# A change to a kernel

A Trainium2 kernel in raw Bass. Each change is traced through the code before it is run; then its result is given, and at the end why.

## The inputs

From the reference program:

~~~python
kernel_name = 'mk_gnn_resnorm_d4_gnn_r32_4c6b42'
~~~

The reference program's inputs, by name, type and shape:

~~~text
x: float32 [3125, 256]
src: int32 [50000]
dst: int32 [50000]
edge_type_3: int32 [50000]
edge_weight: float32 [50000]
L0_gnn_W: float32 [256, 256]
L0_gnn_b: float32 [256]
L0_gnn_mag_w: float32 [1, 256]
L0_gnn_mag_b: float32 [1]
L0_gnn_attn_w: float32 [1, 512]
L1_gnn_Win: float32 [256, 256]
L1_gnn_b_in: float32 [256]
L1_gnn_Wq: float32 [3, 256, 256]
L1_gnn_bq: float32 [3, 256]
L1_gnn_Wk: float32 [3, 256, 256]
L1_gnn_bk: float32 [3, 256]
L1_gnn_Wv: float32 [3, 256, 256]
L1_gnn_bv: float32 [3, 256]
L1_gnn_Eemb: float32 [3, 3, 256]
L1_gnn_Wo: float32 [3, 256, 256]
L1_gnn_bo: float32 [3, 256]
L1_gnn_ln_g: float32 [3, 256]
L1_gnn_ln_b: float32 [3, 256]
L1_gnn_W1: float32 [256, 256]
L1_gnn_b1: float32 [256]
L1_gnn_W2: float32 [256, 256]
L1_gnn_b2: float32 [256]
L2_gnn_W: float32 [256, 256]
L2_gnn_att_src: float32 [8, 32]
L2_gnn_att_dst: float32 [8, 32]
L2_gnn_bias: float32 [256]
L2_gnn_gamma: float32 [256]
L2_gnn_beta: float32 [256]
~~~

## The kernel

This version passes the check below. Parts that the changes do not touch are left out, as marked.

~~~python
from contextlib import ExitStack, contextmanager
import concourse.bass as bass
from concourse import mybir
ALU = mybir.AluOpType
ACT = mybir.ActivationFunctionType
AX = mybir.AxisListType
F32 = mybir.dt.float32
BF16 = mybir.dt.bfloat16
I32 = mybir.dt.int32
P = 128
N, D, E = 3125, 256, 50000
NT = -(-N // P)
NP = NT * P
LASTN = N - (NT - 1) * P
RT = 392
BT = 4
KEYPAD = NP - 1
LO = 64
NBS = 16
SB = NP // NBS
TS = 592
QB = 4
NQ = TS // QB
NBD = 32
DB = NP // NBD
TD = 496
GT = 16
RING, ROWS, LAG = 11, 8, 6
HROW, SPLITS = D + 12, 3
# ... lines 30 to 34 left out
CS = 64
HS, HL = CS // 2, 5
CB = 4
# ... lines 38 to 53 left out
    def link(ins):
        count[0] += 1
        ins.then_inc(sem, 1)
        eng.wait_ge(sem, count[0])
    return link
def constants(nc, K, dram):
    with phase(nc, "const", "iota memset chain load eye last") as (block, s):
        @block.gpsimd
        def _(pool):
# ... lines 63 to 74 left out
            pool.affine_select(out=K["ident"][:, :], in_=K["ident"][:, :], compare_op=ALU.not_equal, fill=1.0,
                               base=0, pattern=[[-1, P]], channel_multiplier=1).then_inc(s["eye"], 1)
            pool.affine_select(out=K["earlier"][:, :], in_=K["earlier"][:, :], compare_op=ALU.is_gt, fill=0.0,
                               base=0, pattern=[[-1, P]], channel_multiplier=1).then_inc(s["eye"], 1)
            pool.affine_select(out=K["later"][:, :], in_=K["later"][:, :], compare_op=ALU.is_gt, fill=0.0,
                               base=0, pattern=[[1, P]], channel_multiplier=-1).then_inc(s["eye"], 1)
        @block.sync
        def _(sp):
# ... lines 83 to 88 left out
            full = E // RT
# ... lines 90 to 99 left out
            dve.tensor_copy(K["row"][:, :], K["i_row"][:, :]).then_inc(s["chain"], 1)
# ... lines 101 to 105 left out
    def link(ins):
        count[0] += 1
        assert count[0] <= per
        ins.then_inc(sem, 1)
        eng.wait_ge(sem, i * per + count[0])
    return link
def sort_prepare(dve, K, B, s):
    W, T, SB, TG, full = B["W"], B["T"], B["SB"], B["TG"], [P, RT]
    i_t, blk, place, placei, rawrec, padrec, here, run = (B[n] for n in
                                                          ("i_t", "blk", "place", "placei", "rawrec", "padrec", "here", "run"))
    cnt, til, til_i, tcol, bt, bti, junk, ps_o, ps_n = (B[n] for n in
                                                        ("cnt", "til", "til_i", "tcol", "bt", "bti", "junk", "ps_o", "ps_n"))
    link = linker(dve, s["chain"])
# ... lines 119 to 147 left out
        link(dve.scalar_tensor_tensor(out=junk[:, g % 2, :], in0=til[:, 1, :], scalar=tcol[:, g:g + 1],
                                      in1=K["ones"][:, 0:1].broadcast_to([P, SB]), op0=ALU.is_le, op1=ALU.mult,
                                      accum_out=bt[:, g:g + 1]))
# ... lines 151 to 188 left out
def scatter(pool, rec, placei, rawrec, sc, top=None):
# ... lines 190 to 201 left out
    for q in range(2):
        pool.wait_ge(sc[q], 128 * ((RT // 8 + 1 - q) // 2))
def sort_tables(nc, K, tag, T, W, rec, oth, kl, trow, pairs, mtab=None, ohtab=None):
    TG, NQ, FULL = -(-T // P), T // QB, T // P
    with ExitStack() as ctx:
        def sb(name, shape, dt=F32):
            return ctx.enter_context(nc.sbuf_tensor(f"{tag}_{name}", shape, dt))
# ... lines 209 to 214 left out
        with phase(nc, tag + "c", "load kl turned cp kb st0 st1 done rowf") as (block, s):
            st = [s["st0"], s["st1"]]
            @block.sync
            def _(sp):
                sp.dma_start(recs[:, :, :].rearrange("p j c -> p (j c)"),
                             rec.rearrange("(p j) c -> p (j c)", p=P)).then_inc(s["load"], 16)
# ... lines 221 to 230 left out
                else:
                    for n in range(W + 1):
# ... lines 233 to 235 left out
                        sp.dma_start(ohtab[n:n + 1, FULL * P * P:T * P].rearrange("a (t e) -> (a t) e", e=P),
                                     ohr[0:T - FULL * P, n % 2, FULL, :]).then_inc(st[n % 2], 16)
# ... lines 238 to 240 left out
            def _(dve):
                if mtab is None:
                    four = trow[:, :].rearrange("p (a b) -> p a b", b=4)
                    dve.tensor_scalar(pairs[:, :], four[:, :, 3], 8, None, ALU.logical_shift_left).then_inc(s["rowf"], 1)
                    for u in (2, 1, 0):
                        dve.wait_ge(s["rowf"], 5 - 2 * u)
                        dve.tensor_tensor(pairs[:, :], pairs[:, :], four[:, :, u], ALU.bitwise_or).then_inc(s["rowf"], 1)
# ... lines 248 to 264 left out
                for g in range(TG):
                    w = min(P, T - g * P)
                    dve.wait_ge(s["turned"], g + 1)
# ... lines 268 to 271 left out
                if mtab is not None:
                    for g in range(TG):
                        w = min(P, T - g * P)
                        ins = dve.tensor_tensor(kb[0:w, 0, g, :], kT[0:w, g, :], kT[0:w, g, :], ALU.mult)
                    ins.then_inc(s["kb"], 1)
                else:
                    for n in range(W + 1):
                        if n >= 2:
                            dve.wait_ge(st[n % 2], 32 * (n // 2))
                        dve.tensor_scalar(ohr[:, n % 2, :, :], kT[:, :, :], float(n) if n < W else 0.0, None,
                                          ALU.is_equal if n < W else ALU.is_lt).then_inc(s["kb"], 1)
            @block.tensor
            def _(pe):
                pe.wait_ge(s["kl"], 1)
                for g in range(TG):
                    w = min(P, T - g * P)
                    pe.transpose(ps_k[g][0:w, :], kl[:, g * P:g * P + w], K["ident"][:, :]).then_inc(s["turned"], 1)
def type_counts(nc, K, cnttab):
    NH, W3, NB, full = NP // LO, TYPES * LO, RT // BT, [P, RT]
    with ExitStack() as ctx:
        def sb(name, shape, dt=F32):
            return ctx.enter_context(nc.sbuf_tensor(f"tc_{name}", shape, dt))
# ... lines 294 to 298 left out
        with phase(nc, "tc", "chain hot cnt hist st") as (block, s):
            @block.vector
            def _(dve):
# ... lines 302 to 308 left out
                with dve.Fori(0, NB // 2) as i:
                    for par in range(2):
                        j = i * (2 * BT) + par * BT
                        dve.wait_ge(s["cnt"], i * 2 + par + 1)
                        dve.tensor_tensor(oh_hi[:, par], K["row"][:, 0:NH].unsqueeze(1).broadcast_to([P, BT, NH]),
                                          hi[:, bass.ds(j, BT)].unsqueeze(2).broadcast_to([P, BT, NH]),
                                          ALU.is_equal).then_inc(s["hot"], 1)
                        dve.tensor_tensor(oh_lo[:, par], K["row"][:, 0:W3].unsqueeze(1).broadcast_to([P, BT, W3]),
                                          tlo[:, bass.ds(j, BT)].unsqueeze(2).broadcast_to([P, BT, W3]),
                                          ALU.is_equal).then_inc(s["hot"], 1)
# ... lines 319 to 321 left out
            def _(pe):
                pe.sem_inc(s["cnt"], 2)
                pe.matmul(ps_h[0:NH, 0:W3], K["zero"][:, 0:NH], K["zero"][:, 0:W3], start=True, stop=False,
                          skip_group_check=True)
                with pe.Fori(0, NB // 2) as i:
                    for par in range(2):
                        pe.wait_ge(s["hot"], i * 4 + par * 2 + 2)
# ... lines 329 to 338 left out
def rotation_place(dve, K, B, s):
    rec, none, place, act_f, a, b, c, half_pi, tot, nbi, nbf, placei, batches = (B[n] for n in "rec none place act_f a b c half_pi tot nbi nbf placei batches".split())
    link = linker(dve, s["chain"])
# ... lines 342 to 346 left out
    link(dve.scalar_tensor_tensor(out=b[:, :], in0=a[:, :], scalar=-PI2_A, in1=K["raw_w"][:, :],
                                  op0=ALU.mult, op1=ALU.add))
    link(dve.scalar_tensor_tensor(out=a[:, :], in0=a[:, :], scalar=-PI2_B, in1=b[:, :],
                                  op0=ALU.mult, op1=ALU.add))
# ... lines 351 to 357 left out
    link(dve.scalar_tensor_tensor(out=rec[:, :, 2], in0=b[:, :], scalar=-2.0, in1=b[:, :],
                                  op0=ALU.mult, op1=ALU.mult))
    link(dve.scalar_tensor_tensor(out=rec[:, :, 3], in0=b[:, :], scalar=2.0, in1=c[:, :],
                                  op0=ALU.mult, op1=ALU.mult))
    link(dve.tensor_tensor(a[:, :], rec[:, :, 0], rec[:, :, 1], ALU.min))
# ... lines 363 to 365 left out
    dve.tensor_copy(tot[:, 0:1], place[:, RT - 1:RT]).then_inc(s["pads"], 1)
    dve.wait_ge(s["mm"], 1)
    link(dve.tensor_scalar(place[:, :], place[:, :], B["ps_y"][:, 0:1], -1.0 - 2.0 * P * RT, ALU.add, ALU.add))
    link(dve.tensor_tensor(place[:, :], place[:, :], act_f[:, :], ALU.mult))
    link(dve.tensor_scalar(place[:, :], place[:, :], 2.0 * P * RT, None, ALU.add))
    dve.tensor_copy(placei[:, :], place[:, :]).then_inc(s["placed"], 1)
    link(dve.tensor_scalar(nbi[:, 0:1], B["ps_y"][0:1, 1:2], float(2 * CS * CB - 1), None, ALU.add))
    link(dve.tensor_scalar(nbi[:, 1:2], nbi[:, 0:1], (2 * CS * CB).bit_length() - 1, None, ALU.logical_shift_right))
    link(dve.tensor_copy(nbf[:, 0:1], nbi[:, 1:2]))
    link(dve.tensor_scalar(nbf[:, 1:2], nbf[:, 0:1], 1.0, None, ALU.max))
    link(dve.tensor_copy(batches[:, :], nbf[:, 1:2]))
    dve.sem_inc(s["nb"], 1)
def rotation_angles(act, K, B, s):
    a, b, c, half_pi = (B[n] for n in "a b c half_pi".split())
    act.wait_ge(s["sin"], 1)
    act.activation(b[:, :], a[:, :], ACT.Sin, scale=0.5).then_inc(s["sins"], 1)
    act.wait_ge(s["sin"], 2)
    act.activation(c[:, :], c[:, :], ACT.Sin, bias=half_pi[:, 0:1], scale=-0.5).then_inc(s["sins"], 1)
def rotation_count(pe, K, B, s):
    tot, ps_y = (B[n] for n in "tot ps_y".split())
    pe.wait_ge(s["pads"], 2)
    pe.matmul(ps_y[:, 0:1], K["later"][:, :], tot[:, 0:1], start=True, stop=True, skip_group_check=True)
    pe.matmul(ps_y[:, 1:2], K["ones"][:, :], tot[:, 0:1], start=True, stop=True,
              skip_group_check=True).then_inc(s["mm"], 1)
def rotation_blank(sp, K, B, s):
    none, c, steps = (B[n] for n in "none c steps".split())
    sp.wait_ge(s["pads"], 1)
    for half in range(2):
        sp.dma_start(steps[0:P * RT].rearrange("(p h j) c -> p h (j c)", p=P, h=2)[:, half, :],
                     none[:, :, :].rearrange("p j c -> p (j c)")).then_inc(s["padst"], 16)
# ... lines 396 to 416 stand in the diff
    link(dve.tensor_scalar(kc[:, 2:3], kc[:, 0:1], HL, 1, ALU.logical_shift_right, ALU.bitwise_and))
    link(dve.tensor_copy(rc[:, 0:1], kc[:, 2:3]))
# ... lines 419 to 441 stand in the diff
        I, J, C1, SN = (rec2[:, :, q] for q in range(4))
        link(dve.tensor_tensor(w[:, 0, :], J, I, ALU.subtract))
        link(dve.scalar_tensor_tensor(out=w[:, 1, :], in0=w[:, 0, :], scalar=rc[:, 0:1], in1=I,
                                      op0=ALU.mult, op1=ALU.add))
        link(dve.scalar_tensor_tensor(out=w[:, 2, :], in0=w[:, 0, :], scalar=rc[:, 0:1], in1=J,
                                      op0=ALU.mult, op1=ALU.subtract))
        link(dve.tensor_scalar(oth[:, :], w[:, 2, :], -1.0, float(D - 1), ALU.mult, ALU.min))
        link(dve.tensor_scalar(own[:, h, :], w[:, 1, :], float(D - 1), None, ALU.min))
        link(dve.tensor_scalar(w[:, 3, :], w[:, 0, :], 0.0, rc[:, 0:1], ALU.not_equal, ALU.max))
        link(dve.scalar_tensor_tensor(out=w[:, 4, :], in0=w[:, 1, :], scalar=float(D), in1=w[:, 3, :],
                                      op0=ALU.is_lt, op1=ALU.mult))
        link(dve.tensor_tensor(alpha[:, :], w[:, 4, :], C1, ALU.mult))
        link(dve.scalar_tensor_tensor(out=beta[:, :], in0=SN, scalar=rc[:, 1:2], in1=w[:, 4, :],
# ... lines 455 to 485 stand in the diff
    dve.sem_inc(s["free"], 1)
# ... lines 487 to 546 stand in the diff
        pe.wait_ge(s["ms"], k * CB + c + 1)
# ... lines 548 to 559 stand in the diff
    n = pe.value_load(batches[0:1, 0:1], min_val=1, max_val=NCB // 2)
    pe.wait_ge(s["init"], 1)
    both = M[:, :, :].rearrange("p q n -> p (q n)")
    pe.matmul(ps_m[:, :, :].rearrange("p q n -> p (q n)"), K["ident"][:, :], both, start=True, stop=True,
# ... lines 564 to 604 stand in the diff
                    mm = pe.matmul(ps_R[c // 2][:, c % 2, q, :], Bm[:, h, c, q * P:(q + 1) * P], TF[:, c, :],
                                   start=True, stop=True, skip_group_check=True)
# ... lines 607 to 635 stand in the diff
            ins.then_inc(s["rs"], 1)
    for c in range(CB):
        kept(n * 2, c)
def rotation_fetch(sp, K, B, s):
    rec2, batches, steps = (B[n] for n in "rec2 batches steps".split())
    def fetch(b):
        sp.wait_ge(s["free"], b + 1)
        for g in range(2):
            for r in range(2):
                at = g * CS + r * HS
                sp.dma_start(rec2[at:at + HS, :, :],
                             steps[bass.ds(b * (CS * CB), CS * CB), :].rearrange("(c g k) f -> g k c f", g=2, k=HS)[g]
                             ).then_inc(s["rec"], 16)
    sp.wait_ge(s["nb"], 1)
    n = sp.value_load(batches[0:1, 0:1], min_val=1, max_val=NCB // 2)
    sp.wait_ge(s["listed"], 1)
    fetch(0)
    with sp.Fori(0, n) as i:
        for h in range(2):
            fetch(i * 2 + h + 1)
def order_and_rotate(nc, K, by_target, by_source, steps, batches, M):
    with ExitStack() as ctx:
        def sb(name, shape, dt=F32):
# ... lines 659 to 677 stand in the diff
        sorts = []
        for i, given in enumerate((by_target, by_source)):
            W, T = given["W"], given["T"]
            SB, TG = NP // W, -(-T // P)
            q = given["tag"]
            sorts.append(dict(
                given, **temps, SB=SB, TG=TG, placei=sb(q + "placei", full, I32), rawrec=sb(q + "rawrec", [P, RT, 2], I32),
                padrec=sb(q + "padrec", [P, T, 2], I32), cnt=sb(q + "cnt", [P, SB]), til=sb(q + "til", [P, 4, SB]),
# ... lines 686 to 694 stand in the diff
        with phase(nc, "or", names, K["marks"]) as (block, s):
            sems = [{n: s[f"{q['tag']}_{n}"] for n in each.split()} for q in sorts]
            sc = K["marks"]
# ... lines 698 to 704 stand in the diff
                pool.wait_ge(s["placed"], 1)
                scatter(pool, steps, B["placei"], B["rec"], sc[0:2], P * RT - 1)
                pool.sem_inc(s["listed"], 1)
                for q, t, pair in zip(sorts, sems, (sc[2:4], sc[4:6])):
                    pool.wait_ge(t["padst"], 16)
                    pool.wait_ge(t["placed"], 1)
                    scatter(pool, q["rec"], q["placei"], q["rawrec"], pair)
            @block.sync
            def _(sp):
                rotation_blank(sp, K, B, s)
                for q, t in zip(sorts, sems):
                    sort_store(sp, q, t)
                rotation_fetch(sp, K, B, s)
                for t in sems:
                    sp.wait_ge(t["row"], 16)
            @block.vector
            def _(dve):
                rotation_place(dve, K, B, s)
                for q, t in zip(sorts, sems):
                    sort_prepare(dve, K, q, t)
# ... lines 725 to 736 left out
def segment_sums(nc, tag, K, H, W, htab, adtab, estab, blocks, quads, ohtab, oth, kl, accT, selftab):
    HC = max(1, H // 4)
    H4 = H // HC
    M = H4 * NBD
# ... lines 741 to 747 left out
    with ExitStack() as ctx:
        def sb(name, shape, dt=F32):
            return ctx.enter_context(nc.sbuf_tensor(f"{tag}_{name}", shape, dt))
        def pb(name, shape):
            return ctx.enter_context(nc.psum_tensor(f"{tag}_{name}", shape, F32))
# ... lines 753 to 761 left out
        own, far = sb("own", [P, H]), sb("far", [P, 2])
        adp = sb("adp", [P, SPLITS, HC, TD], BF16) if S2 > 1 else None
        with ExitStack() as cp:
# ... lines 765 to 770 left out
            with phase(nc, tag + "p", "bt load bto adb esb mm cp btx consts") as (block, s):
# ... lines 772 to 781 left out
                def _(dve):
# ... lines 783 to 786 left out
                    dve.tensor_reduce(sel[:, :], K["ident"][:, :].rearrange("p (h n) -> p n h", n=NBD), AX.X,
                                      ALU.add).then_inc(s["btx"], 1)
                    link(dve.tensor_reduce(quad4[:, :], K["ident"][:, :].rearrange("p (h n) -> p h n", n=NBD), AX.X, ALU.add))
                    dve.wait_ge(s["btx"], 4)
                    dve.tensor_copy(quad[:, :].rearrange("p (h n) -> p h n", n=NBD),
                                    quad4[:, :].unsqueeze(2).broadcast_to([P, 4, NBD])).then_inc(s["btx"], 1)
                    link(dve.tensor_reduce(own[96:128, :], K["ident"][96:128, ROW0:ROW0 + SPLITS * H]
                                           .rearrange("p (s h) -> p h s", h=H), AX.X, ALU.add))
                    link(dve.tensor_scalar(far[:, 0:1], K["ident"][:, PAD:PAD + 1], -FAR, None, ALU.mult))
                    link(dve.tensor_scalar(far[:, 1:2], K["ident"][:, PAD:PAD + 1], FAR, None, ALU.mult))
# ... lines 797 to 807 left out
                    dve.tensor_scalar(bto[:, :], btx[0:DB, 1:1 + TD], K["col"][0:DB, :], None, ALU.is_equal).then_inc(s["bto"], 1)
# ... lines 809 to 829 left out
                def _(act):
                    for c in range(HC if estab is not None else 0):
                        act.wait_ge(s["mm"], HC + c + 1)
                        act.activation(est[0:M, c, :], ps_p[HC + c][0:M, 0:TD], ACT.Copy).then_inc(s["esb"], 1)
        cm = ctx.enter_context(ExitStack())
        sm = lambda name, shape, dt=F32: cm.enter_context(nc.sbuf_tensor(f"{tag}_{name}", shape, dt))
        pm = lambda name, shape: cm.enter_context(nc.psum_tensor(f"{tag}_{name}", shape, F32))
# ... lines 837 to 839 left out
        R = sm("R", [P, 2, GT, C], BF16)
# ... lines 841 to 845 left out
        B = sm("B", [P, 2, SPLITS, S2, HC, GT], BF16)
# ... lines 847 to 856 left out
        ps_y = pm("psy", [P, 3, NBD])
        with ExitStack() as rs:
            rings = [rs.enter_context(nc.semaphore(f"{tag}_ring{r}")) for r in range(RING)]
            names = ("zero clear turn row ctl peak group A adst drop keep spread sel R scale D dc lx dx exd hot E agg take grow "
                     + " ".join(f"oh{r}" for r in range(ROWS)))
            with phase(nc, tag + "m", names, rings) as (block, s):
# ... lines 863 to 891 left out
                def _(act):
                    act.wait_ge(s["zero"], 1)
                    for g in range(2 if S2 > 1 else 0):
                        act.activation(B[0:M, g, :, 0], adp[0:M, :, :, g * GT:(g + 1) * GT],
                                       ACT.Copy).then_inc(s["adst"], 1)
                    for st in range(STEPS):
# ... lines 898 to 903 left out
                        if st % PER == 1 and st >= PER + 1 and st // PER - 1 < NG:
# ... lines 905 to 908 left out
                            for lo, hi in ((0, 64), (64, 96)):
                                ins = act.activation(R[lo:hi, g % 2].rearrange("p t (q h) -> p h q t", h=H4),
# ... lines 911 to 935 left out
                def _(pe):
# ... lines 937 to 942 left out
                    for st in range(STEPS):
                        c, b = st - LAG, st - 1
                        if st < NBT:
# ... lines 946 to 948 left out
                            for u in range(4):
                                tr = pe.matmul(ps_t[ROW0:ROW0 + SPLITS * H, u, :], hg[:, st % RING, u, D:W].bitcast(BF16)[:, 0:SPLITS * H],
# ... lines 951 to 970 left out
                        if st % PER == 1 and st >= PER + 1 and st // PER - 1 < NG:
# ... lines 972 to 977 left out
                            for h in range(H4):
                                for n in range(SPLITS):
                                    mm = pe.matmul(ps_x[n * NBD:(n + 1) * NBD, h].rearrange("p s c t -> p (s c t)"),
                                                   K["identb"][0:M, h * NBD:(h + 1) * NBD],
                                                   B[0:M, g % 2, n].rearrange("p s c t -> p (s c t)"), start=True, stop=True,
                                                   skip_group_check=True)
                            mm.then_inc(s["sel"], 1)
                        if 0 <= c - 2 < NBT:
# ... lines 986 to 989 left out
                            for u in range(4):
# ... lines 991 to 996 left out
                                mm = pe.matmul(ps_g[e % 2][0:H, u, 2, :], exd[:, e % 3, u, :],
                                               hot[:, e // PER % 2, (e % PER) * 4 + u, :], start=True, stop=True,
                                               skip_group_check=True)
                            mm.then_inc(s["agg"], 1)
                            if (e + 1) % PER == 0 and (e + 1) // PER < NG:
# ... lines 1002 to 1005 left out
                                if H > 1:
                                    pe.matmul(ps_y[:, 0:2, :].rearrange("p v n -> p (v n)"), quad[:, :],
                                              spread[:, g % 2].rearrange("p c n -> p (c n)"), start=True, stop=True,
                                              skip_group_check=True)
# ... lines 1010 to 1017 left out
                def _(dve):
# ... lines 1019 to 1035 left out
                    for st in range(STEPS):
# ... lines 1037 to 1043 left out
                        if 0 <= f < NBT:
                            four = dve.value_load(quads[0:1, f:f + 1], min_val=0, max_val=2 ** 31 - 1)
                            at = [((four >> (8 * u) if u else four) & 255).with_bounds(min_val=0, max_val=DB - 1) for u in range(4)]
# ... lines 1047 to 1078 left out
                                dve.tensor_tensor(hot[:, g % 2], K["row"][:, 0:NBD].unsqueeze(1).broadcast_to([P, GT, NBD]),
                                                  kl[:, g * GT:(g + 1) * GT].unsqueeze(2).broadcast_to([P, GT, NBD]),
                                                  ALU.is_equal).then_inc(s["hot"], 1)
# ... lines 1082 to 1134 left out
        if selftab is not None:
            TQ, NQ4 = 124, TD // 124
            with ExitStack() as cf:
# ... lines 1138 to 1143 left out
                ps_f = [cf.enter_context(nc.psum_tensor(f"{tag}_psf{i}", [P, HC, P], F32)) for i in range(4)]
                ps_k = cf.enter_context(nc.psum_tensor(f"{tag}_psk", [P, 512], F32))
                with phase(nc, tag + "f", "load turn pT chain mm sw ex st") as (block, s):
# ... lines 1147 to 1159 left out
                    def _(pe):
                        for q in range(NQ4):
                            for k in range(HC):
                                tr = pe.transpose(ps_f[q][0:TQ, k, :], peaks[:, k, q * TQ:(q + 1) * TQ], K["ident"][:, :])
# ... lines 1164 to 1182 left out
                            ins = dve.tensor_scalar(lastT[:, q, :], K["row"][0:TQ, 0:DB], bc[:, 0, q:q + 1], bc[:, 2, q:q + 1],
                                                    ALU.is_equal, ALU.mult)
# ... lines 1185 to 1196 left out
def sums_to_nodes(nc, tag, K, H, accT, acc, htab, Hd, selftab, selfs):
    with ExitStack() as ctx:
        ps = [ctx.enter_context(nc.psum_tensor(f"{tag}_psb{i}", [P, 512], F32)) for i in range(4)]
# ... lines 1200 to 1222 left out
def project(nc, tag, K, src, w, dst, C=D, bias=None, entry=ACT.Copy):
    with ExitStack() as ctx:
        xT = ctx.enter_context(nc.sbuf_tensor(f"{tag}_xT", [P, 3, 2, P], F32))
        ps_x = [ctx.enter_context(nc.psum_tensor(f"{tag}_psx{i}", [P, 2, P], F32)) for i in range(2)]
        ps_o = [ctx.enter_context(nc.psum_tensor(f"{tag}_pso{i}", [P, 512], F32)) for i in range(4)]
# ... lines 1228 to 1230 left out
                def turn(t):
                    if t >= 2:
                        pe.wait_ge(s["xT"], t - 1)
                    for k in range(2):
                        tr = pe.transpose(ps_x[t % 2][:, k, :], src[:, t, k * P:(k + 1) * P], K["ident"][:, :])
                    tr.then_inc(s["turn"], 1)
# ... lines 1237 to 1279 left out
                link(dve.tensor_scalar(co[:, 0:1], K["ident"][:, 0:1], -FAR, None, ALU.mult))
                link(dve.tensor_scalar(co[:, 1:2], K["ident"][:, 1:2], 2.0 * FAR, None, ALU.mult))
                link(dve.tensor_scalar(co[:, 2:3], K["ident"][:, 2:3], -FAR, None, ALU.mult))
# ... lines 1283 to 1290 left out
        def sb(name, shape, dt=F32):
            return ctx.enter_context(nc.sbuf_tensor(f"at_{name}", shape, dt))
        def pb(name, shape):
            return ctx.enter_context(nc.psum_tensor(f"at_{name}", shape, F32))
# ... lines 1295 to 1335 left out
                def turn(t):
                    if t >= 2:
                        pe.wait_ge(s["xT"], t - 1)
                    for k in range(2):
                        tr = pe.transpose(ps_x[t % 2][:, k, :], Hd[:, t, k * P:(k + 1) * P], K["ident"][:, :])
                    tr.then_inc(s["turn"], 1)
# ... lines 1342 to 1383 left out
def edge_attention(nc, K, kvtab, qtab, mtab, oth, kl, pairs, kv, acc):
    G, R = HEADS1, 4
    HN = G * NBS
    with ExitStack() as ctx:
        def sb(name, shape, dt=F32):
            return ctx.enter_context(nc.sbuf_tensor(f"ea_{name}", shape, dt))
        def pb(name, shape):
            return ctx.enter_context(nc.psum_tensor(f"ea_{name}", shape, F32))
# ... lines 1392 to 1442 left out
                def turn(b, i, r, later):
                    pe.wait_ge(kv_s[r], i * (16 * QB) + 16 * QB)
                    if later:
                        pe.wait_ge(s["kT"], b)
                    for u in range(QB):
                        for k in range(2):
                            tr = pe.transpose(ps_t[:, u, k, :], kv[:, r, u, k * P:(k + 1) * P], K["ident"][:, :])
                    tr.then_inc(s["turn"], 1)
# ... lines 1451 to 1567 left out
                dve.tensor_tensor(hot[:, :, :], K["row"][:, 0:NBS].unsqueeze(1).broadcast_to([P, TS, NBS]),
                                  kl[:, :].unsqueeze(2).broadcast_to([P, TS, NBS]), ALU.is_equal).then_inc(s["hot"], 1)
# ... lines 1570 to 1582 left out
        def sb(name, shape, dt=F32):
            return ctx.enter_context(nc.sbuf_tensor(f"au_{name}", shape, dt))
        def pb(name, shape):
            return ctx.enter_context(nc.psum_tensor(f"au_{name}", shape, F32))
# ... lines 1587 to 1592 left out
        ps_m = [pb(f"psm{i}", [P, D]) for i in range(4)]
        ps_y = pb("psy", [P, D])
# ... lines 1595 to 1721 left out
    st, X = K["st"], K["X"][:, :, :]
# ... lines 1723 to 1765 left out
def dense(nc, tag, K, src, w, b, dst, entry=ACT.Copy):
# ... lines 1767 to 1769 left out
def type_rows(nc, K):
    with nc.psum_tensor("ps_ty", [P, 512], F32) as ps, phase(nc, "ty", "mm cp") as (block, s):
# ... lines 1772 to 1781 left out
    st, X = K["st"], K["X"][:, :, :]
# ... lines 1783 to 1821 left out
    st, X = K["st"], K["X"][:, :, :]
# ... lines 1823 to 1861 left out
        def sb(name, shape, dt=F32):
            return ctx.enter_context(nc.sbuf_tensor(name, shape, dt))
        def scratch(name, shape, dt=F32):
            return nc.dram_tensor(name, shape, dt, kind="Internal").ap()
        K = dict(
            marks=[ctx.enter_context(nc.semaphore(f"mark{i}")) for i in range(6)],
            rings=[ctx.enter_context(nc.semaphore(f"ring{i}")) for i in range(4)], mrow=sb("mrow", [P, NBS * NBS], BF16),
            X=sb("X", [P, NT, D]), st=sb("st", [P, 4, NT]),
            ident=sb("ident", [P, P]), identb=sb("identb", [P, P], BF16), earlier=sb("earlier", [P, P]), ones=sb("ones", [P, P]), zero=sb("zero", [P, D + LO], BF16), later=sb("later", [P, P]),
            col=sb("col", [P, 1]), row=sb("row", [P, 2 * P]),
        )
        rows = lambda w: w.rearrange("(k p) n -> p k n", p=P)
# ... lines 1874 to 2000 left out
~~~

## The check

Each version is built for the chip and then run in the instruction-level simulator with its race detector on. The run must end, and the outputs must be finite and agree with the reference within bounds. A version can fail by a data race, a semaphore race, a deadlock, NaN or inf, wrong values, a read of memory that it has not written, or a refusal by the build. The simulator fills memory that was never written with NaN and refuses most reads of bytes that still belong to an earlier tile.

## Change 1, to the kernel above

~~~diff
--- before.py
+++ after.py
@@ -396,21 +396,19 @@
     sp.dma_start(steps[P * RT:P * RT + CS * CB].rearrange("(p j) c -> p (j c)", p=P),
                  none[:, 0:CS * CB // P, :].rearrange("p j c -> p (j c)")).then_inc(s["padst"], 16)
 def rotation_masks(dve, K, B, s):
-    LV = (CS - 1).bit_length()
     ki, kc, kf, kcf, mask, maskT, rc, Y, M = (B[n] for n in "ki kc kf kcf mask maskT rc Y M".split())
     link = linker(dve, s["chain2"])
     dve.wait_ge(s["iota"], 2)
     link(dve.tensor_scalar(kc[:, 1:2], kc[:, 0:1], HS - 1, None, ALU.bitwise_and))
-    link(dve.tensor_scalar(kc[:, 2:3], kc[:, 0:1], 1, HS, ALU.logical_shift_right, ALU.bitwise_and))
-    link(dve.tensor_tensor(kc[:, 1:2], kc[:, 1:2], kc[:, 2:3], ALU.bitwise_or))
-    for v in range(LV):
-        link(dve.tensor_scalar(ki[:, 1, :], ki[:, 0, :], CS - 1, v, ALU.bitwise_and, ALU.logical_shift_right))
+    for v in range(HL):
+        link(dve.tensor_scalar(ki[:, 1, :], ki[:, 0, :], HS - 1, v, ALU.bitwise_and, ALU.logical_shift_right))
         link(dve.tensor_copy(kf[:, :], ki[:, 1, :]))
         link(dve.tensor_scalar(kc[:, 2:3], kc[:, 1:2], v, None, ALU.logical_shift_right))
         link(dve.tensor_scalar(kc[:, 3:4], kc[:, 2:3], 1, None, ALU.bitwise_and))
         link(dve.tensor_copy(kcf[:, 0:2], kc[:, 2:4]))
-        link(dve.tensor_scalar(kcf[:, 2:3], kcf[:, 0:1], -1.0, None, ALU.add))
-        link(dve.tensor_scalar(mask[:, v, :], kf[:, :], kcf[:, 2:3], kcf[:, 1:2], ALU.is_equal, ALU.mult))
+        if v == 0:
+            link(dve.tensor_scalar(kcf[:, 2:3], kcf[:, 0:1], -1.0, None, ALU.add))
+            link(dve.tensor_scalar(mask[:, :], kf[:, :], kcf[:, 2:3], kcf[:, 1:2], ALU.is_equal, ALU.mult))
         link(dve.tensor_scalar(kcf[:, 2:3], kcf[:, 0:1], 1.0, None, ALU.add))
         link(dve.tensor_scalar(kcf[:, 3:4], kcf[:, 1:2], -1.0, 1.0, ALU.mult, ALU.add))
         link(dve.tensor_scalar(maskT[:, v, :], kf[:, :], kcf[:, 2:3], kcf[:, 3:4], ALU.is_equal, ALU.mult))
@@ -419,23 +417,21 @@
     for g in range(2):
         at = slice(g * CS, (g + 1) * CS)
         link(dve.tensor_copy(B["eye"][at, :], K["ident"][at, at]))
-    link(dve.memset(B["V"][:, :, :, :].rearrange("p c k n -> p (c k n)"), 0.0))
     link(dve.memset(B["TF"][:, :, :].rearrange("p c n -> p (c n)"), 0.0))
     link(dve.tensor_scalar(rc[:, 1:2], rc[:, 0:1], 2.0, -1.0, ALU.mult, ALU.add))
     for q in range(2):
         link(dve.tensor_scalar(Y[:, :], K["row"][:, :], float(-q * P), None, ALU.add))
         link(dve.tensor_scalar(M[:, q, :], Y[:, :], K["col"][:, 0:1], None, ALU.is_equal))
     link(dve.memset(B["R"][:, :, :, :].rearrange("p c q n -> p (c q n)"), 0.0))
-    link(dve.memset(B["S"][:, :, :].rearrange("p c n -> p (c n)"), 0.0))
+    link(dve.memset(B["S"][:, 1].rearrange("p c n -> p (c n)"), 0.0))
     dve.sem_inc(s["S"], 1)
     dve.sem_inc(s["init"], 1)
 def rotation_vector(dve, K, B, s):
-    LV = (CS - 1).bit_length()
-    NCH = 9 + 2 * (2 * CB + 1) + 7
+    NCH = 9 + 8 + 2 + 3 + 9
     mask, maskT, rc, rec2, w, own, oth, alpha, beta, la, lb = (B[n] for n in
                                                                "mask maskT rc rec2 w own oth alpha beta la lb".split())
-    Lm, Am, Bm, Bx, S, T, TF, Y, ps_r, ps_a, ps_w, ps_y, batches = (B[n] for n in
-                                                                    "Lm Am Bm Bx S T TF Y ps_r ps_a ps_w ps_y batches".split())
+    Am, Bm, Bx, S, T, TF, Y, ps_r, ps_a, ps_w, ps_y, batches = (B[n] for n in
+                                                                "Am Bm Bx S T TF Y ps_r ps_a ps_w ps_y batches".split())
     early, late = slice(0, CS), slice(CS, 2 * CS)
     def parameters(link, b, h):
         dve.wait_ge(s["rec"], b * 64 + 64)
@@ -455,31 +451,41 @@
                                       op0=ALU.mult, op1=ALU.mult))
         dve.sem_inc(s["free"], 1)
         dve.sem_inc(s["par"], 1)
-    def rights(link, h):
-        for c in range(CB):
+    def rights(link, h, cs, last):
+        for c in cs:
             link(dve.tensor_scalar(Bm[:, h, c, :], K["row"][:, :], own[:, h, c:c + 1], alpha[:, c:c + 1],
                                    ALU.is_equal, ALU.mult))
             link(dve.tensor_scalar(Bx[:, c, :], K["row"][:, :], oth[:, c:c + 1], beta[:, c:c + 1],
                                    ALU.is_equal, ALU.mult))
-        link(dve.tensor_tensor(Bm[:, h], Bm[:, h], Bx[:, :, :], ALU.add))
-    def lefts(link, b, h):
-        dve.wait_ge(s["row"], b + 1)
-        for c in range(CB):
-            link(dve.tensor_scalar(la[:, c, :], ps_r[:, c, :], own[:, h, c:c + 1], alpha[:, c:c + 1],
+        if last:
+            link(dve.tensor_tensor(Bm[:, h], Bm[:, h], Bx[:, :, :], ALU.add))
+    def lefts(link, h, cs):
+        for c in cs:
+            link(dve.tensor_scalar(la[:, h, c, :], ps_r[:, c, :], own[:, h, c:c + 1], alpha[:, c:c + 1],
                                    ALU.is_equal, ALU.mult))
             link(dve.tensor_scalar(lb[:, c, :], ps_r[:, c, :], oth[:, c:c + 1], beta[:, c:c + 1],
                                    ALU.is_equal, ALU.mult))
-        link(dve.tensor_tensor(la[:, :, :], la[:, :, :], lb[:, :, :], ALU.add))
+    def joined(link, h):
+        link(dve.tensor_tensor(la[:, h], la[:, h], lb[:, :, :], ALU.add))
         dve.sem_inc(s["l"], 1)
-    def levels(link, h):
-        for c in range(CB):
-            ins = dve.tensor_tensor(Lm[:, h, c], la[:, c, :].unsqueeze(1).broadcast_to([P, LV, P]), mask[:, :, :], ALU.mult)
+        for at in (early, late):
+            ins = dve.tensor_tensor(T[at, h, :, 0, :], la[at, h, :, at],
+                                    mask[at, :].unsqueeze(1).broadcast_to([CS, CB, CS]), ALU.mult)
         link(ins)
     def turned(link, b, h):
         dve.wait_ge(s["turn"], b + 1)
-        for c in range(CB):
-            ins = dve.tensor_tensor(Am[:, h, c], ps_a[:, c, :].unsqueeze(1).broadcast_to([P, LV, P]), maskT[:, :, :], ALU.mult)
+        link(dve.tensor_tensor(T[:, h, :, 1, :], ps_a[:, :, :],
+                               maskT[:, 0, :].unsqueeze(1).broadcast_to([P, CB, CS]), ALU.mult))
+        link(dve.tensor_tensor(T[:, h].rearrange("p c k n -> p (c k) n"), T[:, h].rearrange("p c k n -> p (c k) n"),
+                               B["eye"][:, :].unsqueeze(1).broadcast_to([P, 2 * CB, CS]), ALU.add))
+        for v in range(1, HL):
+            ins = dve.tensor_tensor(Am[:, v - 1], ps_a[:, :, :],
+                                    maskT[:, v, :].unsqueeze(1).broadcast_to([P, CB, CS]), ALU.mult)
         link(ins)
+        dve.sem_inc(s["ti"], 1)
+    def added(b, h, v):
+        dve.wait_ge(s["w"], b * HL + v)
+        dve.tensor_tensor(T[:, h], ps_w[:, :, :, :], T[:, h], ALU.add).then_inc(s["tt"], 1)
     def copied(k, c):
         dve.wait_ge(s["y"], k * CB + c + 1)
         dve.tensor_copy(Y[:, :], ps_y[:, :]).then_inc(s["ys"], 1)
@@ -487,60 +493,81 @@
     n = dve.value_load(batches[0:1, 0:1], min_val=1, max_val=NCB // 2)
     link = linker(dve, s["chain4"])
     parameters(link, 0, 0)
-    rights(link, 0)
-    lefts(link, 0, 0)
-    levels(link, 0)
+    dve.wait_ge(s["row"], 1)
+    lefts(link, 0, range(CB))
+    joined(link, 0)
     turned(link, 0, 0)
+    rights(link, 0, range(CB), True)
+    added(0, 0, 1)
     with dve.Fori(0, n) as i:
         for h in range(2):
             b = i * 2 + h
+            g = 1 - h
             link = loop_linker(dve, s["chain3"], b, NCH)
+            parameters(link, b + 1, g)
+            copied(b, 0)
+            dve.tensor_tensor(S[:, h], K["row"][:, :].unsqueeze(1).broadcast_to([P, CB, D]),
+                              own[:, h, :].unsqueeze(2).broadcast_to([P, CB, D]), ALU.is_equal).then_inc(s["S"], 1)
+            dve.wait_ge(s["tt"], b * 3 + 1)
+            added(b, h, 2)
             dve.wait_ge(s["r"], b + 1)
-            for kind, left in ((0, Lm), (1, Am)):
-                for at in (early, late):
-                    ins = dve.tensor_tensor(T[at, :, kind, :], left[at, h, :, 0, at],
-                                            B["eye"][at, :].unsqueeze(1).broadcast_to([CS, CB, CS]), ALU.add)
-                    if kind == 0 or at == early:
-                        link(ins)
-            ins.then_inc(s["tt"], 1)
-            for v in range(1, HL):
-                copied(b, v - 1)
-                if v == 1:
-                    parameters(link, b + 1, 1 - h)
-                if v == 2:
-                    rights(link, 1 - h)
-                if v == 3:
-                    lefts(link, b + 1, 1 - h)
-                if v == 4:
-                    levels(link, 1 - h)
-                dve.wait_ge(s["w"], b * HL + v)
-                dve.wait_ge(s["tt"], b * HL + v)
-                dve.tensor_tensor(T[:, :, :, :], ps_w[:, :, :, :], T[:, :, :, :], ALU.add).then_inc(s["tt"], 1)
-            dve.wait_ge(s["tt"], b * HL + HL)
-            link(dve.tensor_copy(TF[early, :, early], T[early, :, 1, :]))
-            link(dve.tensor_copy(TF[late, :, late], T[late, :, 1, :]))
-            dve.sem_inc(s["tz"], 1)
-            turned(link, b + 1, 1 - h)
-            dve.wait_ge(s["m"], b * CB + CB)
-            dve.tensor_tensor(S[:, :, :], K["row"][:, :].unsqueeze(1).broadcast_to([P, CB, D]),
-                              own[:, h, :].unsqueeze(2).broadcast_to([P, CB, D]), ALU.is_equal).then_inc(s["S"], 1)
+            dve.wait_ge(s["row"], b + 2)
+            lefts(link, g, (0, 1))
+            copied(b, 1)
+            lefts(link, g, (2, 3))
+            dve.wait_ge(s["tt"], b * 3 + 2)
+            added(b, h, 3)
+            joined(link, g)
+            copied(b, 2)
+            rights(link, g, (0, 1), False)
+            dve.wait_ge(s["tt"], b * 3 + 3)
+            dve.wait_ge(s["w"], b * HL + 4)
+            dve.tensor_tensor(TF[late, :, late], ps_w[late, :, 1, :], T[late, h, :, 1, :], ALU.add).then_inc(s["tl"], 1)
+            dve.tensor_tensor(T[early, h, :, 0, :], ps_w[early, :, 0, :], T[early, h, :, 0, :], ALU.add).then_inc(s["te"], 1)
+            dve.tensor_tensor(TF[early, :, early], ps_w[early, :, 1, :], T[early, h, :, 1, :], ALU.add).then_inc(s["tz"], 1)
+            turned(link, b + 1, g)
+            copied(b, 3)
+            rights(link, g, (2, 3), False)
+            added(b + 1, g, 1)
+            rights(link, g, (), True)
     for c in range(CB):
         copied(n * 2, c)
 def rotation_tensor(pe, K, B, s):
-    own, la, Lm, Am, Bm, S, T, TF, V, VX, R, Y = (B[n] for n in "own la Lm Am Bm S T TF V VX R Y".split())
+    own, la, Am, Bm, S, T, TF, X, VX, R, Y = (B[n] for n in "own la Am Bm S T TF X VX R Y".split())
     ps_m, ps_r, ps_a, ps_v, ps_w, ps_R, ps_y, M, batches = (B[n] for n in
                                                             "ps_m ps_r ps_a ps_v ps_w ps_R ps_y M batches".split())
+    early, late = slice(0, CS), slice(CS, 2 * CS)
     def rows(b, h):
         pe.wait_ge(s["par"], b + 1)
         for c in range(CB):
             mm = pe.matmul(ps_r[:, c, :], own[:, h, c:c + 1].broadcast_to([P, P]), K["ident"][:, :],
                            start=True, stop=True, skip_group_check=True)
         mm.then_inc(s["row"], 1)
-    def turn(b):
+    def turn(b, h):
         pe.wait_ge(s["l"], b + 1)
+        pe.sem_inc(s["turns"], 1)
         for c in range(CB):
-            tr = pe.transpose(ps_a[:, c, :], la[:, c, :], K["ident"][:, :])
-        tr.then_inc(s["turn"], 1)
+            for at in (early, late):
+                mm = pe.matmul(ps_a[at, c, :], la[at, h, c, at], K["ident"][at, at], start=True, stop=True,
+                               skip_group_check=True)
+        mm.then_inc(s["turn"], 1)
+    def level(h, v):
+        pe.sem_inc(s["turns"], 1)
+        for c in range(CB):
+            for at in (early, late):
+                mm = pe.matmul(ps_v[at, c, :], Am[at, v - 1, c, :], T[at, h, c, 0, :], start=True, stop=True,
+                               skip_group_check=True)
+        mm.then_inc(s["v"], 1)
+    def closed(h):
+        pe.sem_inc(s["turns"], 1)
+        for c in range(CB):
+            for at in (early, late):
+                pe.matmul(ps_w[at, c, 0, :], T[at, h, c, 1, :], X[at, c, :], start=True, stop=True, skip_group_check=True)
+        for c in range(CB):
+            for at in (early, late):
+                mm = pe.matmul(ps_w[at, c, 1, :], X[at, c, :], T[at, h, c, 1, :], start=True, stop=True,
+                               skip_group_check=True)
+        mm.then_inc(s["w"], 1)
     def ahead(k, c):
         if c == 0:
             pe.wait_ge(s["rs"], k + 1)
@@ -548,12 +575,12 @@
         for q in range(2):
             mm = pe.matmul(ps_y[:, :], R[:, c, q, :], M[:, q, :], start=(q == 0), stop=(q == 1))
         mm.then_inc(s["y"], 1)
-    def applied(k, c):
+    def applied(k, g, c):
         if c == 0:
             pe.wait_ge(s["S"], k + 1)
         pe.wait_ge(s["ys"], k * CB + c + 1)
         for q in range(2):
-            mm = pe.matmul(ps_m[:, q, :], S[:, c, q * P:(q + 1) * P], Y[:, :], start=False, stop=True,
+            mm = pe.matmul(ps_m[:, q, :], S[:, g, c, q * P:(q + 1) * P], Y[:, :], start=False, stop=True,
                            skip_group_check=True)
         mm.then_inc(s["m"], 1)
     pe.wait_ge(s["nb"], 1)
@@ -564,41 +591,45 @@
               skip_group_check=True)
     pe.sem_inc(s["r"], 1)
     rows(0, 0)
-    turn(0)
+    turn(0, 0)
+    pe.wait_ge(s["ti"], 1)
+    level(0, 1)
+    pe.wait_ge(s["vs"], 1)
+    closed(0)
     with pe.Fori(0, n) as i:
         for h in range(2):
             b = i * 2 + h
-            for v in range(1, HL):
-                pe.wait_ge(s["tt"], b * HL + v)
-                for c in range(CB):
-                    for kind, left in ((0, Am), (1, Lm)):
-                        mm = pe.matmul(ps_v[:, c, kind, :], left[:, h, c, v, :], T[:, c, kind, :], start=True, stop=True,
-                                       skip_group_check=True)
-                mm.then_inc(s["v"], 1)
-                ahead(b, v - 1)
+            g = 1 - h
+            for v in range(2, HL):
+                pe.wait_ge(s["tt"], b * 3 + v - 1)
+                level(h, v)
                 if v == 2:
-                    rows(b + 1, 1 - h)
-                if v == 4:
-                    turn(b + 1)
+                    rows(b + 1, g)
+                ahead(b, v - 2)
                 pe.wait_ge(s["vs"], b * HL + v)
-                for c in range(CB):
-                    for kind in range(2):
-                        mm = pe.matmul(ps_w[:, c, kind, :], V[:, c, 1 - kind, :], T[:, c, kind, :], start=True, stop=True,
-                                       skip_group_check=True)
-                mm.then_inc(s["w"], 1)
-                applied(b, v - 1)
-            pe.wait_ge(s["tt"], b * HL + HL)
+                closed(h)
+                applied(b, g, v - 2)
+            turn(b + 1, g)
+            pe.wait_ge(s["tl"], b + 1)
+            pe.sem_inc(s["turns"], 1)
             for c in range(CB):
-                mm = pe.matmul(ps_v[:, c, 1, :], Lm[:, h, c, HL, :], T[:, c, 1, :], start=True, stop=True,
-                               skip_group_check=True)
+                mm = pe.matmul(ps_R[0][early, c // 2, c % 2, 0:CS], la[late, h, c, early], TF[late, c, late],
+                               start=True, stop=True, skip_group_check=True)
             mm.then_inc(s["v"], 1)
+            ahead(b, CB - 1)
+            pe.wait_ge(s["ti"], b + 2)
+            level(g, 1)
+            pe.wait_ge(s["te"], b + 1)
             pe.wait_ge(s["vs"], b * HL + HL)
+            pe.sem_inc(s["turns"], 1)
             for c in range(CB):
-                mm = pe.matmul(ps_w[0:CS, c, 1, :], T[:, c, 0, :], VX[:, c, :], start=True, stop=True,
-                               skip_group_check=True)
+                mm = pe.matmul(ps_R[1][early, c // 2, c % 2, 0:CS], T[early, h, c, 0, :], VX[early, c, :],
+                               start=True, stop=True, skip_group_check=True)
             mm.then_inc(s["w"], 1)
-            pe.wait_ge(s["rs"], b + 1)
             pe.wait_ge(s["tz"], b + 1)
+            pe.wait_ge(s["vs"], b * HL + HL + 1)
+            closed(g)
+            applied(b, g, CB - 1)
             pe.wait_ge(s["tx"], b + 1)
             for c in range(CB):
                 for q in range(2):
@@ -607,29 +638,34 @@
             mm.then_inc(s["r"], 1)
     for c in range(CB):
         ahead(n * 2, c)
-        applied(n * 2, c)
+        applied(n * 2, 1, c)
 def rotation_scalar(act, K, B, s):
-    V, VX, TF, R, ps_m, ps_v, ps_w, ps_R, M, batches = (B[n] for n in "V VX TF R ps_m ps_v ps_w ps_R M batches".split())
+    X, VX, TF, R, ps_m, ps_v, ps_R, M, batches = (B[n] for n in "X VX TF R ps_m ps_v ps_R M batches".split())
     early, late = slice(0, CS), slice(CS, 2 * CS)
+    def product(b, v):
+        act.wait_ge(s["v"], b * HL + v)
+        act.activation(X[:, :, :], ps_v[:, :, :], ACT.Copy).then_inc(s["vs"], 1)
     def kept(k, c):
         act.wait_ge(s["m"], k * CB + c + 1)
         act.activation(M[:, :, :], ps_m[:, :, :], ACT.Copy).then_inc(s["ms"], 1)
     act.wait_ge(s["nb"], 1)
     n = act.value_load(batches[0:1, 0:1], min_val=1, max_val=NCB // 2)
     act.sem_inc(s["rs"], 1)
+    product(0, 1)
     with act.Fori(0, n) as i:
         for h in range(2):
             b = i * 2 + h
-            for v in range(1, HL):
-                act.wait_ge(s["v"], b * HL + v)
-                for at in (early, late):
-                    ins = act.activation(V[at, :, :, at], ps_v[at, :, :, :], ACT.Copy)
-                ins.then_inc(s["vs"], 1)
-                kept(b, v - 1)
+            for v in range(2, HL):
+                product(b, v)
+                kept(b, v - 2)
             act.wait_ge(s["v"], b * HL + HL)
-            act.activation(VX[:, :, :], ps_v[:, :, 1, :], ACT.Copy).then_inc(s["vs"], 1)
+            act.activation(VX[early, :, :], ps_R[0][early, :, :, 0:CS].rearrange("p a b n -> p (a b) n"),
+                           ACT.Copy).then_inc(s["vs"], 1)
+            product(b + 1, 1)
             act.wait_ge(s["w"], b * HL + HL)
-            act.activation(TF[early, :, late], ps_w[early, :, 1, :], ACT.Copy).then_inc(s["tx"], 1)
+            act.activation(TF[early, :, late], ps_R[1][early, :, :, 0:CS].rearrange("p a b n -> p (a b) n"),
+                           ACT.Copy).then_inc(s["tx"], 1)
+            kept(b, CB - 1)
             act.wait_ge(s["r"], b + 2)
             for q in range(2):
                 ins = act.activation(R[:, 2 * q:2 * q + 2], ps_R[q][:, :, :, :], ACT.Copy)
@@ -659,19 +695,19 @@
             return ctx.enter_context(nc.sbuf_tensor(f"or_{name}", shape, dt))
         def pb(name, shape):
             return ctx.enter_context(nc.psum_tensor(f"or_{name}", shape, F32))
-        full, LV = [P, RT], (CS - 1).bit_length()
+        full = [P, RT]
         B = dict(
             rec=sb("rec", [P, RT, 4]), none=sb("none", [P, RT // 2, 4]), place=sb("rplace", full), placei=sb("rplacei", full, I32),
             act_f=sb("act_f", full), a=sb("a", full), b=sb("b", full), c=sb("c", full), half_pi=sb("half_pi", [P, 1]),
             tot=sb("tot", [P, 2]), nbi=sb("nbi", [1, 2], I32), nbf=sb("nbf", [1, 2]), batches=batches, steps=steps, M=M,
-            ki=sb("ki", [P, 2, P], I32), kc=sb("kc", [P, 4], I32), kf=sb("kf", [P, P]), kcf=sb("kcf", [P, 4]),
-            mask=sb("mask", [P, LV, P]), maskT=sb("maskT", [P, LV, P]), rc=sb("rc", [P, 2]), rec2=sb("rec2", [P, CB, 4]),
+            ki=sb("ki", [P, 2, CS], I32), kc=sb("kc", [P, 4], I32), kf=sb("kf", [P, CS]), kcf=sb("kcf", [P, 4]),
+            mask=sb("mask", [P, CS]), maskT=sb("maskT", [P, HL, CS]), rc=sb("rc", [P, 2]), rec2=sb("rec2", [P, CB, 4]),
             w=sb("w", [P, 6, CB]), own=sb("own", [P, 2, CB]), oth=sb("oth", [P, CB]), alpha=sb("alpha", [P, CB]),
-            beta=sb("beta", [P, CB]), la=sb("la", [P, CB, P]), lb=sb("lb", [P, CB, P]), Lm=sb("Lm", [P, 2, CB, LV, P]),
-            Am=sb("Am", [P, 2, CB, LV, P]), Bm=sb("Bm", [P, 2, CB, D]), Bx=sb("Bx", [P, CB, D]), S=sb("S", [P, CB, D]),
-            T=sb("T", [P, CB, 2, CS]), TF=sb("TF", [P, CB, P]), V=sb("V", [P, CB, 2, P]), VX=sb("VX", [P, CB, CS]), eye=sb("eye", [P, CS]), R=sb("R", [P, CB, 2, P]), Y=sb("Y", [P, D]),
-            ps_m=pb("psm", [P, 2, D]), ps_r=pb("psr", [P, CB, P]), ps_a=pb("psa", [P, CB, P]),
-            ps_v=pb("psv", [P, CB, 2, CS]), ps_w=pb("psw", [P, CB, 2, CS]), ps_R=[pb(f"psR{i}", [P, 2, 2, P]) for i in range(2)],
+            beta=sb("beta", [P, CB]), la=sb("la", [P, 2, CB, P]), lb=sb("lb", [P, CB, P]),
+            Am=sb("Am", [P, HL - 1, CB, CS]), Bm=sb("Bm", [P, 2, CB, D]), Bx=sb("Bx", [P, CB, D]), S=sb("S", [P, 2, CB, D]),
+            T=sb("T", [P, 2, CB, 2, CS]), TF=sb("TF", [P, CB, P]), X=sb("X", [P, CB, CS]), VX=sb("VX", [P, CB, CS]), eye=sb("eye", [P, CS]), R=sb("R", [P, CB, 2, P]), Y=sb("Y", [P, D]),
+            ps_m=pb("psm", [P, 2, D]), ps_r=pb("psr", [P, CB, P]), ps_a=pb("psa", [P, CB, CS]),
+            ps_v=pb("psv", [P, CB, CS]), ps_w=pb("psw", [P, CB, 2, CS]), ps_R=[pb(f"psR{i}", [P, 2, 2, P]) for i in range(2)],
             ps_y=pb("psy", [P, D]))
         temps = dict(i_t=sb("i_t", full, I32), blk=sb("blk", full), place=sb("place", full), here=sb("here", [P, 3, RT]),
                      run=sb("run", [P, 3, RT]))
@@ -686,9 +722,10 @@
                 til_i=sb(q + "til_i", [P, 2, SB], I32), tcol=sb(q + "tcol", [P, TG]), bt=sb(q + "bt", [P, TG]),
                 bti=sb(q + "bti", [P, TG], I32), junk=sb(q + "junk", [P, 2, SB]),
                 ps_o=B["ps_R"][i][:, :, :, :].rearrange("p a b c -> p (a b c)"),
-                ps_n=B[("ps_v", "ps_w")[i]][:, :, :, :].rearrange("p a b c -> p (a b c)")))
+                ps_n=(B["ps_w"][:, :, :, :].rearrange("p a b c -> p (a b c)") if i else
+                      B["ps_v"][:, :, :].rearrange("p a c -> p (a c)"))))
         names = "chain chain2 chain3 chain4 S sin sins mm pads padst placed nb init listed iota"
-        names += " rec free par row l turn v vs w tt tx tz r rs y ys m ms"
+        names += " rec free par row l turn v vs w tt ti tl te tx tz turns r rs y ys m ms"
         each = "chain cnt offs pads padst here run put tiles tilest placed row"
         for given in (by_target, by_source):
             names += "".join(f" {given['tag']}_{n}" for n in each.split())
@@ -698,7 +735,7 @@
             @block.gpsimd
             def _(pool):
                 ki, kc = B["ki"], B["kc"]
-                pool.iota(ki[:, 0, :], pattern=[[HS, 2], [0, 2], [1, HS]], base=0, channel_multiplier=0).then_inc(s["iota"], 1)
+                pool.iota(ki[:, 0, :], pattern=[[0, 2], [1, HS]], base=0, channel_multiplier=0).then_inc(s["iota"], 1)
                 pool.iota(kc[:, 0:1], pattern=[[0, 1]], base=0, channel_multiplier=1).then_inc(s["iota"], 1)
                 pool.sem_inc(s["ms"], 1)
                 pool.wait_ge(s["padst"], 48)
~~~

### Trace

1. Hunks in order.
- `rotation_masks`: six levels become `HL` = 5, the key is `kc & 31`, `mask` keeps only level 0, the `V` memset goes, and only `S[:, 1]` is zeroed.
- `rotation_vector`: `NCH` changes; `rights` and `lefts` are split; `joined`, `added` and sems `ti`, `tl`, `te` are new; `Lm` goes.
- `rotation_tensor`: 64x64 block matmuls in `turn`, `level`, `closed`; `S` and `T` get two slots; the cross block uses `ps_R`.
- `rotation_scalar`: `X` replaces `V`; `VX` and `TF` read `ps_R`; `kept` moves.
- Allocation: new shapes, `ps_a` and `ps_v` at 1 KiB, `ps_n` alias 256 wide; iota pattern `[[0, 2], [1, HS]]`.

2. Masks. The iota gives 2 x 32 = 64 values for `ki[:, 0, :]`, which is `CS` wide. Partition p has k = p & 31, its role is bit 5 and its group is bit 6. At v = 0 `mask` selects odd k against column k-1. For v = 0..4 `maskT` selects rows with bit 0 against kf = key+1. The sixth level covered the whole late-by-early block, so `la[late, h, c, early]` needs no mask.

3. Does `NCH` = 9+8+2+3+9 = 31 match the trip? A smaller link count would stall the next `loop_linker` wait. `parameters` links 9. The two `lefts` calls link 4+4. `joined` links `la` and the last `T` write, so 2. `turned` links 3. `rights` links 4+4+1. The sum is 31, equal to the constant.

4. Algebra. `Am` is the masked transpose, so `level` gives X = L T0. `closed` gives T1ᵀX = T0 L T0 and XᵀT1, its transpose, and `added` adds both. T0 starts as `la*mask` and T1 as `ps_a*maskT`; the `eye` add covers all 2*CB slices. The cross block is `la[late,early]ᵀ @ TF[late,late]`, then `T[early,0]ᵀ @ VX`, landing in `TF[early, :, late]`. That is T_eᵀ Xᵀ T_lᵀ, the quantity formerly taken through `Lm[..., HL, :]`.

5. Counts of v, vs, w, tt.
- The preamble gives v=1, vs=1, w=1, tt=1.
- In trip b, `level` for v = 2,3,4 reaches 5b+2..5b+4, the `ps_R[0]` group 5b+5, and `level(g,1)` 5b+6.
- ACT's `product` and `VX` give vs the same values; PE waits on 5b+v, then `HL+HL`-style 5b+5, then 5b+6.
- w runs alike: the `ps_R[1]` group is 5b+5 and `closed(g)` is 5b+6, which `added(b + 1, g, 1)` awaits as (b+1)*5+1.
- tt goes 3b+1, 3b+2, 3b+3, then 3(b+1)+1.
With b=0 the waits are 1,2,3; with b=5 they are 16,17,18. No count is off.

6. Can a trip deadlock?
- DVE starts with `parameters(b+1)`, giving par=b+2. PE does level 2, `rows(b+1)`, `ahead(b,0)`; DVE's `copied(b,0)` then clears. PE's `closed` needs only ACT's product.
- DVE's `added(2)` releases level 3 and `ahead(b,1)`, which needs `kept(b,0)`, thus `applied(b,g,0)`: S >= b+1 and ys 4b+1 are available.
- `copied(b,1)` and `added(3)` follow, releasing level 4 and `ahead(b,2)`. DVE's `joined` precedes `copied(b,2)` and has no wait of its own on PE.
- After `applied(b,g,2)`, PE takes `turn` (l = b+2 given) and waits tl. DVE issues tl, te, tz from w = 5b+4, then `turned`, giving ti = b+2.
- PE runs `ps_R[0]`, `ahead(b,3)`, `level(g,1)`. ACT does `VX`, then `product(b+1,1)`, then waits w = 5b+5; PE needs only te and vs 5b+5 for that.
- `closed(g)` needs vs 5b+6, already produced. `applied(b,g,3)` needs `copied(b,3)`, which DVE does after `turned` and before `added(b+1)`. ACT's `kept(b,3)` follows tx; r = b+2 and rs = b+2 close the trip.
No cycle appears.

7. Slots of `S`. At b=0, `applied(0, 1, c)` reads the zeroed `S[:, 1]`; `S[:, 0]` is first read at b=1, after its write raised S to 2. Does the write of `S[:, h]` race with `applied(b-1, ...)`, which reads that slot? `copied(b,0)` precedes it, and its y comes from `ahead(b,0)`, issued after those matmuls and held by `ms`. At the end b=2n-1 has h=1, so `applied(n * 2, 1, c)` reads the slot just written, with S = 2n+1.

8. Are `la`, `T`, `Bm`, `TF` overwritten while PE reads them? `dve.wait_ge(s["r"], b + 1)` stands before `lefts(link, g, ...)`; r = b+1 is raised by the last matmul group of trip b-1, behind every read of slot g there. The PE page states that matmuls start and complete in program order, so that one increment covers them. `Am` has one slot: `turned` waits for turn b+2, behind level 4. PE learns that `Bm[:, h]` is complete through tl/tz of trip b, which follow its linked sum. ACT's `TF[early, :, late]` is held by its earlier r wait.

9. `ps_R` as scratch. PE's cross writes come after `ahead(b,0)` waited rs = b+1, so the copies to `R` are done. The full products over the same bytes wait vs 5b+5 (through 5b+6) and tx b+1. ACT reads `ps_R[0]` while PE writes `ps_y` and `ps_v`, and reads `ps_R[1]` while PE writes `ps_w` and `ps_m`: other banks.

10. Could the half-sized `ps_a` and `ps_v` share a bank and collide? Assume they do. PE's turn follows vs 5b+4, so ACT no longer reads `ps_v`. DVE reads `ps_a` in `turned` until ti, and `level(g,1)` waits ti. ACT's next `ps_v` read follows that level. The sharing would be harmless, and their groups never accumulate across instructions. `ps_m`, the running accumulator, fills its own 2 KiB.

11. Block matmuls. Early and late are row tiles 0 and 64, writing partitions 0-63 and 64-127 of one bank. The Trainium skill's PSUM page reports collisions per bank and quadrant; these quadrants differ. `ps_R[0][early]` takes row tile 64 and column tile 0, starts that are legal. `turns` is incremented and never awaited, so it can block nothing.

12. Remaining operands. `turned`, `added` and the tl/te/tz adds have one PSUM input each, and their SBUF operands share start partitions. `VX` rows 64-127 are never read; `X`, `T` and `ps_v` are written on both halves first. SBUF shrinks with `Lm` gone. The `ps_n` alias for i = 0 is now 256 columns; its uses are left out, though the visible tables have SB at most 200.

13. Weighing: counts, buffers and banks all close. The riskiest new access is the reuse of `ps_R[0]` as scratch for the cross block, closed by `pe.wait_ge(s["rs"], k + 1)` before it and the vs wait after it. The residual doubt is the unseen width of `ps_n` use and the build's view of mixed row tiles. The forecast is that the version passes.

Verdict before the run: it passes the check (chance of passing: 85 in 100).

### Result

The version passed the check. It also gave the right result on a Trainium2 chip.

## Why change 1 passed

A near version deadlocked:

~~~text
DeadlockException: Deadlock detected!
simulate(): machine quiescent with 23 timeline(s) still parked — deadlock:
  Core 0: DVE waits for an instruction of its own.
  The program has branches, so an instruction said to be still to come may never run.
  Core 0: DVE is stuck at I-7196 (TensorScalarPtr, kernel.py:440): or_chain3 (Sem120) is 32 and must be >= 33. DVE I-6994 (TensorTensor, kernel.py:439) adds 1 on each pass of its loop, and DVE is stuck in that loop at I-7196; 61 more instructions would add to it.
[cut]
~~~

From that version to this one:

~~~diff
--- before.py
+++ after.py
@@ -428,5 +428,5 @@
     dve.sem_inc(s["init"], 1)
 def rotation_vector(dve, K, B, s):
-    NCH = 9 + 9 + 2 + 3 + 9
+    NCH = 9 + 8 + 2 + 3 + 9
     mask, maskT, rc, rec2, w, own, oth, alpha, beta, la, lb = (B[n] for n in
                                                                "mask maskT rc rec2 w own oth alpha beta la lb".split())
~~~

The place that could most easily have broken is the constant in `NCH = 9 + 8 + 2 + 3 + 9`. The rule comes from the code: `loop_linker` asserts only `count[0] <= per`, so a constant that is too large builds, while each link waits for `i * per + count[0]`. Trip b therefore starts from b times NCH, and that must equal the links really issued.

Counted per trip:
- `parameters`: 9.
- Two `lefts` calls of 4: 8.
- `joined`: 2.
- `turned`: 3.
- Three `rights` calls, 4 + 4 + 1: 9.

The sum is 31.

The near version, with `9 + 9 + 2 + 3 + 9`, has 32. Its first trip links 31 times and passes. At b = 1 the first link of `parameters` raises chain3 to 32, but the wait is 1 * 32 + 1 = 33. The message states exactly this: `or_chain3 (Sem120) is 32 and must be >= 33`, with DVE parked inside its own loop. I-6994 and the 61 more instructions are the 62 links of the loop body (two trips of 31); 32 of them have already run on this pass, and no further increment can come until DVE gets past the stuck instruction.

The other reused storage is held by printed waits: `la` and `T` by `s["r"]`, the scratch in `ps_R` by `s["rs"]`, then `s["vs"]` and `s["tx"]`. The version also ran correctly on the chip.

The trace in hindsight. The forecast was right. Step 3 decided it: it counted 31 links against the constant, the equality that the near version breaks. Step 12 rested on left-out lines for the width used in `ps_n`; step 10 assumed that `ps_a` and `ps_v` share a bank and showed this harmless. Step 11 took collisions per quadrant. The PSUM page also quotes AWS that different row tiles may not use one bank at the same time, while its measured errors are for one bank and quadrant; the step left that quotation out. The pass, together with the correct chip result, settles the `ps_n` doubt and, for the chip run made, the mixed row tiles.

To carry over. When links are regrouped inside a loop whose linker waits for trip times a constant plus a count, recount every link per trip: the printed assert catches only a constant that is too small, and one that is too large stalls at the second trip.
